# Compressed interaction network over gathered embeddings with a ReLU MLP top

A Trainium2 kernel in raw Bass, and a series of changes to it. Each change is traced through the code, then its result is given.

The kernel handles 512 samples in four chunks of 128: the compute engines unroll the first and last and run the middle two in a hardware loop, and the sync engine unrolls the first and loops over the other three. GPSIMD gathers embedding rows. ScalarE and VectorE split them into bf16 parts, TensorE transposes and spreads them, and the sync queue stores the rows to DRAM and reloads them broadcast into `x0b`. Layer 0 squares pairwise sums on ScalarE, while layers 1 and 2 multiply `x0b` by activations on VectorE and GPSIMD; all products pass through the rings `z_v`, `z_g` and `z_a` to TensorE, which accumulates in `acc`. ScalarE evicts `acc` through a ReLU, VectorE sums over the embedding dimension into `features`, and a three-layer MLP runs at the end. Explicit counting semaphores order the engines, and the `Plan` tables fix which engine makes each product and where side work is hooked in.

## The inputs

The reference program's inputs, by name, type and shape:

~~~text
dense_ctx: float32 [512, 16]
ids: int32 [512, 32]
tbl_0: float32 [1000, 16]
tbl_1: float32 [1250, 16]
tbl_2: float32 [125000, 16]
tbl_3: float32 [1000, 16]
tbl_4: float32 [1000, 16]
tbl_5: float32 [1000, 16]
tbl_6: float32 [1000, 16]
tbl_7: float32 [125000, 16]
tbl_8: float32 [1000, 16]
tbl_9: float32 [12500, 16]
tbl_10: float32 [12500, 16]
tbl_11: float32 [12500, 16]
tbl_12: float32 [1000, 16]
tbl_13: float32 [1000, 16]
tbl_14: float32 [1250, 16]
tbl_15: float32 [125000, 16]
tbl_16: float32 [1250, 16]
tbl_17: float32 [1250, 16]
tbl_18: float32 [1000, 16]
tbl_19: float32 [12500, 16]
tbl_20: float32 [125000, 16]
tbl_21: float32 [12500, 16]
tbl_22: float32 [1250, 16]
tbl_23: float32 [125000, 16]
tbl_24: float32 [125000, 16]
tbl_25: float32 [125000, 16]
tbl_26: float32 [1000, 16]
tbl_27: float32 [1000, 16]
tbl_28: float32 [1250, 16]
tbl_29: float32 [1000, 16]
tbl_30: float32 [1000, 16]
tbl_31: float32 [1250, 16]
W_top1: float32 [208, 512]
b_top1: float32 [512]
W_top2: float32 [512, 256]
b_top2: float32 [256]
W_top3: float32 [256, 1]
L0_rec_W0: float32 [32, 32, 64]
L0_rec_W1: float32 [32, 64, 64]
L0_rec_W2: float32 [32, 64, 64]
~~~

## The kernel

This version passes the check below.

~~~python
from contextlib import ExitStack
import concourse.bass as bass
from concourse import mybir
B, M, D, K = 512, 32, 16, 64
P = 128
NCH = B // P
GRP = 512
PAIR = 2 * GRP
COLS = P * D
NT0 = M // 2 // 4 + 1
NQ = NT0 - 1
NT = M * K // P
TG = 2
NG = NT // TG
AHEAD = 2
H1, H2 = 512, 256
RING_V = 5
RING_G = 2
RING_A = 2
class Plan:
    def __init__(self, phases, pool_tiles, gathers, l0_pair1, split, turn, spread, l0_pair0, sums):
        self.phases, self.pool_tiles = phases, pool_tiles
        self.gathers = gathers
        self.l0_pair1 = l0_pair1
        self.split, self.turn, self.spread = split, turn, spread
        self.l0_pair0 = l0_pair0
        self.sums = sums
        self.vector, self.pool = {}, {}
        v = g = 0
        for ph in phases:
            for t in range(NT):
                self.vector[ph, t], self.pool[ph, t] = v, g
                if self.by_pool(ph, t):
                    g += 1
                else:
                    v += 1
        self.vector_total, self.pool_total = v, g
    def by_pool(self, ph, t):
        return t in self.pool_tiles[ph]
    def vector_after(self, ph, t):
        return self.vector[ph, t] + (not self.by_pool(ph, t))
    def pool_after(self, ph, t):
        return self.pool[ph, t] + self.by_pool(ph, t)
WARM = 34
EARLY = 28
GATHERS_BEFORE = (6, 9)
BODY = Plan(phases=[(1, 0), (1, 1), (2, 0), (2, 1)],
            pool_tiles={(1, 0): (7, 13), (1, 1): (2, 5, 8, 11, 14), (2, 0): (2, 5, 8, 11, 14), (2, 1): (5, 11)},
            gathers={(1, 0): (9, 8), (1, 1): (0, 0, 0, 0, 0), (2, 0): (0, 0, 0, 0, 0)},
            l0_pair1=[((1, 0), t) for t in (0, 2, 4, 6, 8, 10)],
            split=[((1, 1), 11), ((1, 1), 14)], turn=((2, 0), 3), spread=[((2, 0), 9), ((2, 0), 11)],
            l0_pair0=[((2, 1), t) for t in (0, 2, 4, 6, 8, 10)],
            sums={((1, 0), 5): (0, 0), ((1, 1), 3): (0, 1), ((1, 1), 7): (1, 0), ((2, 0), 6): (1, 1),
                  ((2, 1), 6): (2, 0)})
FIRST = Plan(phases=[(1, 0), (2, 0), (1, 1), (2, 1)],
             pool_tiles={(1, 0): (8, 14), (2, 0): (3, 6, 9, 11, 14), (1, 1): (2, 5, 8, 11, 14), (2, 1): (5, 11)},
             gathers={(1, 0): (9, 8), (2, 0): (0, 0, 0, 0, 0), (1, 1): (0, 0, 0, 0, 0)},
             l0_pair1=[((1, 0), 2), ((1, 0), 4), ((1, 0), 6), ((1, 0), 8), ((2, 0), 0), ((2, 0), 0)],
             split=[((2, 0), 6), ((2, 0), 8)], turn=((2, 0), 10), spread=[((2, 0), 12), ((2, 0), 14)],
             l0_pair0=[((1, 1), 9), ((1, 1), 11), ((1, 1), 13), ((1, 1), 15), ((2, 1), 0), ((2, 1), 0)],
             sums={((1, 0), 5): (0, 0), ((2, 0), 6): (1, 0), ((2, 0), 9): (0, 1), ((1, 1), 6): (2, 0),
                   ((2, 1), 4): (1, 1)})
LAST = Plan(phases=BODY.phases,
            pool_tiles={(1, 0): (2, 5, 8, 11, 14), (1, 1): (2, 5, 8, 11, 14), (2, 0): (2, 5, 8, 11, 14),
                        (2, 1): (3, 6, 9, 12, 14)},
            gathers=None, l0_pair1=BODY.l0_pair1, split=[], turn=None, spread=[], l0_pair0=[], sums=BODY.sums)
SUM_BEFORE = ((1, 0), 3)
VN, GN = BODY.vector_total, BODY.pool_total
AN = 2 * NT0
assert VN % RING_V == 0 and GN % RING_G == 0 and AN % RING_A == 0
assert (FIRST.vector_total, FIRST.pool_total) == (VN, GN)
assert FIRST.phases[3] == BODY.phases[3] and FIRST.pool_tiles[2, 1] == BODY.pool_tiles[2, 1]
assert sum(sum(g) for g in FIRST.gathers.values()) == sum(sum(g) for g in BODY.gathers.values()) \
    == M - sum(GATHERS_BEFORE)
def cin_tower(nc, ids, tables, spread, w0, w0_t, w0_diag, w0_mh, w0_hm, w1, w2, w_top1, b_top1,
              w_top2, b_top2, w_top3, dense_t, out):
    f32, bf16, i32 = mybir.dt.float32, mybir.dt.bfloat16, mybir.dt.int32
    ALU, ACT, AX = mybir.AluOpType, mybir.ActivationFunctionType, mybir.AxisListType
    ctx = ExitStack()
    with ctx:
        def sb(name, shape, dt=f32):
            return ctx.enter_context(nc.sbuf_tensor(name, shape, dt))
        def ps(name, shape, dt=f32):
            return ctx.enter_context(nc.psum_tensor(name, shape, dt))
        def sem(name):
            return ctx.enter_context(nc.semaphore(name))
        x0_dram = nc.dram_tensor("x0_dram", (NCH, 2, M, PAIR), f32, kind="Internal").ap()
        x0b = sb("x0b", [P, 2, NT, PAIR])
        w1_sb = sb("w1_sb", [P, NT, K])
        w2_sb = sb("w2_sb", [P, NT, K])
        w0_sb = sb("w0_sb", [P, NT0, K])
        spread_sb = sb("spread_sb", [P, NT0 + 1, P], bf16)
        ids_all = sb("ids_all", [P, NCH, M], i32)
        ids_sb = sb("ids_sb", [P, M], i32)
        rows = sb("rows", [P, M, D])
        parts = sb("parts", [P, D, 4, M], bf16)
        parts_t = sb("parts_t", [P, COLS], bf16)
        x0_rows = sb("x0_rows", [2 * M, PAIR])
        x_pool = sb("x_pool", [P, 2, PAIR])
        z_v = sb("z_v", [P, RING_V, PAIR])
        z_g = sb("z_g", [P, RING_G, PAIR])
        z_a = sb("z_a", [P, RING_A, PAIR])
        x3 = sb("x3", [P, PAIR])
        features = sb("features", [P, 2, B])
        wt1_b = sb("wt1_b", [P, H1])
        b1_sb = sb("b1_sb", [P, H1 // P])
        b2_sb = sb("b2_sb", [P, H2 // P])
        d_part = x3[:, 0:P]
        early = x0b[:, 1, :, :].rearrange("p t c -> p (t c)")
        w0_all = early[0:M, 0:M * K]
        w0_all_t = early[0:M, M * K:2 * M * K]
        w0_sum = early[0:M, 2 * M * K:2 * M * K + K]
        w0_twice = early[0:M, 2 * M * K + K:2 * M * K + 2 * K]
        w0_add = early[:, 2 * M * K + 2 * K:2 * M * K + 2 * K + (NT0 - 1) * K].rearrange("p (t k) -> p t k", k=K)
        late = x0b[:, 0, :, :].rearrange("p t c -> p (t c)")
        wt1_a = late[:, 0:H1]
        wt2 = late[:, 3072:4096].rearrange("p (t n) -> p t n", n=H2)
        wt3 = late[:, 4096:4098]
        h1 = late[:, 5120:5120 + H1 // P * B].rearrange("p (t c) -> p t c", c=B)
        h2 = late[:, 7168:7168 + H2 // P * B].rearrange("p (t c) -> p t c", c=B)
        y_sb = late[:, 8192:8192 + P]
        acc = ps("acc", [P, 2, GRP])
        x_ps = ps("x_ps", [P, 2, PAIR])
        q_ps = ps("q_ps", [P, PAIR])
        turned = q_ps[:, :].bitcast(bf16)
        ids_in, ids_ready = sem("ids_in"), sem("ids_ready")
        consts_in, w0_in, w1_in, w2_in, top_in = (sem(n) for n in ("consts_in", "w0_in", "w1_in", "w2_in", "top_in"))
        zero_done, w0_step, w0_ready = sem("zero_done"), sem("w0_step"), sem("w0_ready")
        gathered = sem("gathered")
        part0_done, rest1_done, part1_done = sem("part0_done"), sem("rest1_done"), sem("part1_done")
        split_done = sem("split_done")
        turn_done, parts_t_done = sem("turn_done"), sem("parts_t_done")
        spread_done, x0_rows_done = sem("spread_done"), sem("x0_rows_done")
        x0_stored = [sem(f"x0_stored_{p}") for p in range(2)]
        x0b_in = [[sem(f"x0b_in_{p}_{g}") for g in range(NG)] for p in range(2)]
        q_ready = sem("q_ready")
        z_v_made, z_g_made, z_a_made = sem("z_v_made"), sem("z_g_made"), sem("z_a_made")
        z_v_free, z_g_free, z_a_free = sem("z_v_free"), sem("z_g_free"), sem("z_a_free")
        x_ps_done = [sem(f"x_ps_done_{p}") for p in range(2)]
        acts_out = [sem(f"acts_out_{p}") for p in range(2)]
        acts_free = [sem(f"acts_free_{p}") for p in range(2)]
        gathered_early = sem("gathered_early")
        top_b_in, part2_early = sem("top_b_in"), sem("part2_early")
        parts_t_first = sem("parts_t_first")
        x_ps_half = sem("x_ps_half")
        d_part_done = sem("d_part_done")
        mlp_mm, mlp_act, y_done, y_out = sem("mlp_mm"), sem("mlp_act"), sem("y_done"), sem("y_out")
        sp_step, pool_step = sem("sp_step"), sem("pool_step")
        def q_buffer(pair, j):
            return q_ps[:, :] if j % 2 == 1 else x_ps[:, pair, :]
        def layer0_z(n, first):
            return z_v[:, n % NQ, :] if first else z_a[:, n % RING_A, :]
        def all_gathered(c):
            return 16 * M * (c + 1) - 16 * EARLY
        def steps_at(hooks, ph, t):
            for at, step in hooks:
                if at == (ph, t):
                    step()
        block = ctx.enter_context(nc.Block())
        @block.sync
        def _(sp):
            def x0_round_trip(c, first):
                def store(p):
                    sp.wait_ge(x0_rows_done, 2 * c + p + 1)
                    sp.sem_inc(sp_step, 1)
                    sp.dma_start(x0_dram[c, p], x0_rows[M * p:M * p + M, :]).then_inc(x0_stored[p], 16)
                store(0)
                if not first:
                    store(1)
                for p in range(2):
                    sp.wait_ge(x0_stored[p], 16 * (c + 1))
                    sp.sem_inc(sp_step, 1)
                    if first and p == 1:
                        sp.wait_ge(w0_ready, 1)
                    for g in range(NG):
                        if first and (p, g) == (0, 2):
                            store(1)
                        if first and p * NG + g >= AHEAD:
                            sp.wait_ge(x0b_in[(p * NG + g - AHEAD) // NG][(g - AHEAD) % NG], 16 * TG)
                        if not first:
                            t = TG * g + TG - 1
                            sp.wait_ge(z_v_made, (c - 1) * VN + BODY.vector_after((2, p), t))
                            sp.sem_inc(sp_step, 1)
                            sp.wait_ge(z_g_made, (c - 1) * GN + BODY.pool_after((2, p), t))
                            sp.sem_inc(sp_step, 1)
                        for t in range(TG * g, TG * (g + 1)):
                            src = x0_dram[c, p, 2 * t:2 * t + 2, :]
                            src = src.rearrange("m (o n) -> m o n", o=1).to_broadcast([2, K, PAIR])
                            sp.dma_start(x0b[:, p, t, :], src).then_inc(x0b_in[p][g], 16)
            sp.dma_start(ids_all[:, :, :], ids.rearrange("(c p) f -> p c f", p=P)).then_inc(ids_in, 16)
            x0_round_trip(0, True)
            with sp.Fori(0, NCH - 1) as c:
                x0_round_trip(c + 1, False)
            sp.wait_ge(z_v_made, (NCH - 1) * VN + LAST.vector_after((2, 0), NT - 1))
            sp.wait_ge(z_g_made, (NCH - 1) * GN + LAST.pool_after((2, 0), NT - 1))
            sp.dma_start(wt1_a, w_top1[0:P, :]).then_inc(top_in, 16)
            sp.dma_start(wt2, w_top2.rearrange("(t p) n -> p t n", p=P)).then_inc(top_in, 16)
            sp.dma_start(wt3, w_top3).then_inc(top_in, 16)
            sp.wait_ge(y_done, 1)
            sp.dma_start(out.rearrange("(c b) o -> c (o b)", b=P), y_sb[0:P:P // NCH, :]).then_inc(y_out, 16)
            sp.wait_ge(y_out, 16)
        @block.gpsimd
        def _(pool):
            def start_gathers(c):
                if isinstance(c, int) and c == 0:
                    pool.wait_ge(ids_in, 16)
                    pool.tensor_copy(ids_sb[:, :], ids_all[:, 0, :]).then_inc(ids_ready, 1)
                    pool.wait_ge(ids_ready, 1)
                    return
                pool.wait_ge(gathered, all_gathered(c - 1))
                pool.tensor_copy(ids_sb[:, :], ids_all[:, bass.ds(c, 1), :].rearrange("p c f -> p (c f)"))\
                    .then_inc(ids_ready, 1)
                pool.wait_ge(ids_ready, c + 1)
                pool.sem_inc(pool_step, 1)
                pool.wait_ge(split_done, c)
                pool.sem_inc(pool_step, 1)
            def gather(f, done=gathered):
                pool.indirect_dma_start(rows[:, f, :], None, tables[f],
                                        bass.IndirectOffsetOnAxis(ids_sb[:, f:f + 1], 0)).then_inc(done, 16)
            def phase(ph, c, count, field, gathers=None):
                layer, p = ph
                for n, t in enumerate(count.pool_tiles[ph]):
                    for _ in range(gathers[n] if gathers else 0):
                        gather(field)
                        field += 1
                    if n == 0:
                        pool.wait_ge(acts_out[p], 3 * c + layer + p)
                    pool.wait_ge(x0b_in[p][t // TG], 16 * TG * (c + 1))
                    k = count.pool[ph, t]
                    pool.wait_ge(z_g_free, c * GN + k + 1)
                    pool.tensor_tensor(z_g[:, k % RING_G, :], x_pool[:, p, :], x0b[:, p, t, :],
                                       ALU.mult).then_inc(z_g_made, 1)
                return field
            def from_layer1(c, count, field):
                for ph in count.phases[:3]:
                    field = phase(ph, c, count, field, count.gathers and count.gathers[ph])
            start_gathers(0)
            for f in range(M):
                gather(f, gathered_early if f < EARLY else gathered)
            start_gathers(1)
            for f in range(sum(GATHERS_BEFORE)):
                gather(f)
            from_layer1(0, FIRST, sum(GATHERS_BEFORE))
            with pool.Fori(1, NCH - 1) as c:
                start_gathers(c + 1)
                field = phase((2, 1), c - 1, BODY, 0, GATHERS_BEFORE)
                from_layer1(c, BODY, field)
            phase((2, 1), NCH - 2, BODY, 0)
            from_layer1(NCH - 1, LAST, 0)
            phase((2, 1), NCH - 1, LAST, 0)
        @block.scalar
        def _(act):
            act.dma_start(spread_sb[:, :, :], spread.rearrange("t k p -> k t p")).then_inc(consts_in, 16)
            act.dma_start(w0_sb[:, 0:NT0 - 1, :], w0_mh.rearrange("(t p) k -> p t k", p=P)).then_inc(w0_in, 16)
            act.dma_start(w0_add, w0_hm.rearrange("(t p) k -> p t k", p=P)).then_inc(w0_in, 16)
            act.dma_start(w0_all, w0.rearrange("m h k -> m (h k)")).then_inc(w0_in, 16)
            act.dma_start(w0_all_t, w0_t.rearrange("m h k -> m (h k)")).then_inc(w0_in, 16)
            act.dma_start(w0_twice, w0_diag).then_inc(w0_in, 16)
            act.dma_start(w1_sb[:, :, :], w1.rearrange("(t p) k -> p t k", p=P)).then_inc(w1_in, 16)
            act.dma_start(w2_sb[:, :, :], w2.rearrange("(t p) k -> p t k", p=P)).then_inc(w2_in, 16)
            act.wait_ge(zero_done, 4)
            act.dma_start(wt1_b[0:K + D, :], w_top1[P:3 * K + D, :]).then_inc(top_b_in, 16)
            act.dma_start(features[K:K + D, 1, :], dense_t).then_inc(top_b_in, 16)
            act.dma_start(b1_sb[:, :], b_top1).then_inc(consts_in, 16)
            act.dma_start(b2_sb[:, :], b_top2).then_inc(consts_in, 16)
            def part0(lo=0, hi=M):
                act.activation(parts[:, :, 0, lo:hi].rearrange("p d m -> p m d"), rows[:, lo:hi, :],
                               ACT.Copy).then_inc(part0_done, 1)
            def part1(lo=0, hi=M):
                act.activation(parts[:, :, 1, lo:hi].rearrange("p d m -> p m d"), rows[:, lo:hi, :],
                               ACT.Copy).then_inc(part1_done, 1)
            def turn(c, p):
                act.wait_ge(turn_done, 2 * c + p + 1)
                act.activation(parts_t[:, p * PAIR:(p + 1) * PAIR], turned[:, p * PAIR:(p + 1) * PAIR],
                               ACT.Copy).then_inc(parts_t_done, 1)
            def save_x0(c, p):
                act.wait_ge(spread_done, 2 * c + p + 1)
                act.activation(x0_rows[M * p:M * p + M, :], q_ps[0:M, :], ACT.Copy).then_inc(x0_rows_done, 1)
            def squares(c, p):
                first = isinstance(c, int) and (c, p) == (0, 0)
                for t in range(NT0):
                    n = p * NT0 + t
                    if not first:
                        act.wait_ge(z_a_free, c * AN + n + 1)
                    elif t == NQ:
                        act.wait_ge(z_a_free, RING_A + 1)
                    if t < NQ:
                        act.wait_ge(q_ready, (c * 2 + p) * NQ + t + 1)
                        act.activation(layer0_z(n, first), q_buffer(p, t), ACT.Square).then_inc(z_a_made, 1)
                    else:
                        act.wait_ge(x0_rows_done, 2 * c + p + 1)
                        act.activation(layer0_z(n, first)[0:M, :], x0_rows[M * p:M * p + M, :],
                                       ACT.Square).then_inc(z_a_made, 1)
            def evict(layer, p, c, count=None):
                if layer == 0:
                    act.wait_ge(z_a_free, RING_A + c * AN + (p + 1) * NT0)
                else:
                    act.wait_ge(z_v_free, RING_V + c * VN + count.vector_after((layer, p), NT - 1))
                def relu(dst, half, groups=(0, 1)):
                    for grp in groups:
                        last = act.activation(dst[half * K:(half + 1) * K, grp * GRP:(grp + 1) * GRP],
                                              acc[grp * K:(grp + 1) * K, p, :], ACT.Relu)
                    return last
                if isinstance(c, int) and (c, layer, p) == (0, 0, 0):
                    relu(x_ps[:, p, :], 0, [0])
                    relu(x_ps[:, p, :], 1, [0]).then_inc(x_ps_done[p], 1)
                    act.wait_ge(x_ps_half, 1)
                elif layer < 2:
                    relu(x_ps[:, p, :], 0)
                    relu(x_ps[:, p, :], 1).then_inc(x_ps_done[p], 1)
                act.wait_ge(acts_free[p], 3 * c + layer + 1)
                if layer < 2:
                    relu(x_pool[:, p, :], 0)
                    relu(x_pool[:, p, :], 1).then_inc(acts_out[p], 1)
                else:
                    relu(x3, p).then_inc(acts_out[p], 1)
            act.sem_inc(acts_out[1], 1)
            act.wait_ge(gathered_early, 16 * EARLY)
            part0(0, EARLY)
            act.wait_ge(rest1_done, 1)
            part1(0, EARLY)
            act.wait_ge(gathered, all_gathered(0))
            part0(EARLY, M)
            act.wait_ge(rest1_done, 2)
            part1(EARLY, M)
            turn(0, 0)
            squares(0, 0)
            evict(0, 0, 0)
            def next_split(c):
                act.wait_ge(gathered, all_gathered(c + 1))
                part0()
                act.wait_ge(rest1_done, c + 3)
                part1()
            def next_x0(c):
                turn(c + 1, 0)
                turn(c + 1, 1)
                save_x0(c + 1, 0)
                save_x0(c + 1, 1)
            squares(0, 1)
            evict(1, 0, 0, FIRST)
            evict(0, 1, 0)
            next_split(0)
            act.wait_ge(x0_stored[1], 16)
            next_x0(0)
            evict(2, 0, 0, FIRST)
            squares(1, 0)
            evict(1, 1, 0, FIRST)
            evict(0, 0, 1)
            evict(2, 1, 0, FIRST)
            def chunk(c, count, last):
                squares(c, 1)
                evict(0, 1, c)
                evict(1, 0, c, count)
                if not last:
                    next_split(c)
                evict(1, 1, c, count)
                if not last:
                    next_x0(c)
                evict(2, 0, c, count)
                if not last:
                    squares(c + 1, 0)
                    evict(0, 0, c + 1)
                evict(2, 1, c, count)
            with act.Fori(1, NCH - 1) as c:
                chunk(c, BODY, False)
            chunk(NCH - 1, LAST, True)
            act.wait_ge(consts_in, 48)
            for n in range(H1 // P):
                act.wait_ge(mlp_mm, n + 1)
                act.activation(h1[:, n, :], x_ps[:, n // 2, (n % 2) * GRP:(n % 2 + 1) * GRP], ACT.Relu,
                               bias=b1_sb[:, n:n + 1]).then_inc(mlp_act, 1)
            for n in range(H2 // P):
                act.wait_ge(mlp_mm, H1 // P + n + 1)
                act.activation(h2[:, n, :], q_ps[:, n * GRP:(n + 1) * GRP], ACT.Relu,
                               bias=b2_sb[:, n:n + 1]).then_inc(mlp_act, 1)
            act.wait_ge(mlp_mm, (H1 + H2) // P + 1)
            act.activation(y_sb, acc[:, 0, 0:P], ACT.Copy).then_inc(y_done, 1)
        @block.vector
        def _(dve):
            dve.memset(parts[:, :, 3, :], 0.0).then_inc(zero_done, 1)
            dve.memset(w0_sb[:, NQ, :], 0.0).then_inc(zero_done, 1)
            dve.memset(wt1_b[K:P, :], 0.0).then_inc(zero_done, 1)
            dve.memset(features[K:P, 1, :], 0.0).then_inc(zero_done, 1)
            for p in range(2):
                dve.sem_inc(acts_free[p], 1)
            dve.wait_ge(w0_in, 80)
            w0_pairs = w0_sb[:, 0:NT0 - 1, :]
            dve.tensor_tensor(w0_pairs, w0_pairs, w0_add, ALU.add).then_inc(w0_step, 1)
            dve.tensor_tensor(w0_all, w0_all, w0_all_t, ALU.add).then_inc(w0_step, 1)
            dve.wait_ge(w0_step, 2)
            dve.tensor_scalar(w0_pairs, w0_pairs, 0.5, None, ALU.mult).then_inc(w0_step, 1)
            dve.tensor_reduce(w0_sum, w0_all.rearrange("m (h k) -> m k h", k=K), AX.X, ALU.add).then_inc(w0_step, 1)
            dve.tensor_scalar(w0_twice, w0_twice, 2.0, None, ALU.mult).then_inc(w0_step, 1)
            dve.wait_ge(w0_step, 5)
            twice = w0_sb[P - M:P, NT0 - 2, :]
            dve.tensor_scalar(twice, twice, 0.5, None, ALU.mult).then_inc(w0_step, 1)
            dve.wait_ge(zero_done, 2)
            dve.scalar_tensor_tensor(w0_sb[0:M, NT0 - 1, :], w0_sum, -0.5, w0_twice, ALU.mult,
                                     ALU.add).then_inc(w0_step, 1)
            dve.wait_ge(w0_step, 7)
            dve.sem_inc(w0_ready, 1)
            def split1(n, lo=0, hi=M):
                dve.wait_ge(part0_done, n)
                dve.tensor_tensor(rows[:, lo:hi, :], rows[:, lo:hi, :],
                                  parts[:, :, 0, lo:hi].rearrange("p d m -> p m d"),
                                  ALU.subtract).then_inc(rest1_done, 1)
            def split2(n, lo=0, hi=M):
                dve.wait_ge(part1_done, n)
                return dve.tensor_tensor(parts[:, :, 2, lo:hi].rearrange("p d m -> p m d"), rows[:, lo:hi, :],
                                         parts[:, :, 1, lo:hi].rearrange("p d m -> p m d"), ALU.subtract)
            def sums(layer, p, c):
                n = 3 * c + layer
                dve.wait_ge(acts_out[p], n + 1 + p)
                half = slice(K, P) if layer == 1 else slice(0, K)
                src = x3[p * K:(p + 1) * K, :] if layer == 2 else x_pool[half, p, :]
                src = src.rearrange("p (d b) -> p b d", b=P)
                dst = features[half, layer // 2, bass.ds(c * P, P)]
                if p == 0:
                    dve.tensor_reduce(dst, src, AX.X, ALU.add).then_inc(acts_free[p], 1)
                    return
                if not (isinstance(n, int) and n == 0):
                    dve.wait_ge(d_part_done, n)
                dve.tensor_reduce(d_part[half, :], src, AX.X, ALU.add).then_inc(acts_free[p], 1)
                dve.wait_ge(acts_free[p], n + 2)
                dve.tensor_tensor(dst, dst, d_part[half, :], ALU.add).then_inc(d_part_done, 1)
            def chunk(c, count, first, last):
                hooks = [(at, lambda lp=lp: sums(*lp, c)) for at, lp in count.sums.items()]
                if not first:
                    hooks.append((SUM_BEFORE, lambda: sums(2, 1, c - 1)))
                if not last:
                    hooks += [(count.split[0], lambda: split1(c + 3)),
                              (count.split[1], lambda: split2(c + 3).then_inc(split_done, 1))]
                for ph in count.phases:
                    layer, p = ph
                    for t in range(NT):
                        steps_at(hooks, ph, t)
                        if count.by_pool(ph, t):
                            continue
                        k = count.vector[ph, t]
                        if t == 0:
                            dve.wait_ge(x_ps_done[p], 2 * c + layer)
                        if count.vector[ph, TG * (t // TG)] == k:
                            dve.wait_ge(x0b_in[p][t // TG], 16 * TG * (c + 1))
                        dve.wait_ge(z_v_free, c * VN + k + 1)
                        dve.tensor_tensor(z_v[:, k % RING_V, :], x_ps[:, p, :], x0b[:, p, t, :],
                                          ALU.mult).then_inc(z_v_made, 1)
            split1(1, 0, EARLY)
            split2(1, 0, EARLY).then_inc(part2_early, 1)
            split1(2, EARLY, M)
            split2(2, EARLY, M).then_inc(split_done, 1)
            dve.wait_ge(turn_done, 2)
            dve.tensor_copy(parts_t[:, PAIR:COLS], turned[:, PAIR:COLS]).then_inc(parts_t_first, 1)
            for p in range(2):
                dve.wait_ge(spread_done, p + 1)
                dve.tensor_copy(x0_rows[M * p:M * p + M, :], x_ps[0:M, 1, :]).then_inc(x0_rows_done, 1)
            dve.wait_ge(z_a_free, RING_A + NT0)
            for half in range(2):
                last = dve.tensor_scalar(x_ps[half * K:(half + 1) * K, 0, GRP:PAIR], acc[K:P, 0, :], 0.0, None,
                                         ALU.max)
            last.then_inc(x_ps_half, 1)
            dve.wait_ge(x_ps_half, 1)
            chunk(0, FIRST, True, False)
            with dve.Fori(1, NCH - 1) as c:
                chunk(c, BODY, False, False)
            chunk(NCH - 1, LAST, False, True)
            sums(2, 1, NCH - 1)
        @block.tensor
        def _(pe):
            pe.wait_ge(consts_in, 48)
            pe.wait_ge(zero_done, 2)
            ident = spread_sb[:, NT0, :]
            pe.sem_inc(z_v_free, RING_V)
            pe.sem_inc(z_g_free, RING_G)
            pe.sem_inc(z_a_free, RING_A)
            def turn_parts(c):
                pe.wait_ge(split_done, c + 1)
                for p in range(2):
                    for d in range(p * D // 2, (p + 1) * D // 2):
                        last = pe.transpose(turned[:, d * P:(d + 1) * P],
                                            parts[:, d, :, :].rearrange("p k m -> p (k m)"), ident)
                    last.then_inc(turn_done, 1)
            def spread_to(dst, j, p):
                for n in range(2):
                    cols = slice(p * PAIR + n * GRP, p * PAIR + (n + 1) * GRP)
                    last = pe.matmul(dst[:, n * GRP:(n + 1) * GRP], spread_sb[:, j, :], parts_t[:, cols],
                                     start=True, stop=True)
                return last
            def spread_x0(c, p):
                if p == 0:
                    pe.wait_ge(parts_t_done, 2 * c + 1)
                else:
                    pe.wait_ge(x0_rows_done, 2 * c + 1)
                spread_to(q_ps[:, :], NQ, p).then_inc(spread_done, 1)
            def multiply(w, z, p, start, stop):
                for grp in range(2):
                    last = pe.matmul(acc[grp * K:(grp + 1) * K, p, :], w, z[:, grp * GRP:(grp + 1) * GRP],
                                     start=start, stop=stop)
                return last
            def layer0_steps(c, p):
                def first():
                    if p == 0:
                        pe.wait_ge(x0_rows_done, 2 * (c + 1))
                    else:
                        pe.wait_ge(z_a_made, c * AN + NT0)
                    for j in range(2):
                        spread_to(q_buffer(p, j), j, p).then_inc(q_ready, 1)
                    pe.wait_ge(acts_out[p], 3 * c + 1 if p else 3 * c)
                in_first = isinstance(c, int) and (c, p) == (0, 0)
                def tile(t):
                    n = p * NT0 + t
                    pe.wait_ge(z_a_made, c * AN + n + 1)
                    if t + 2 < NQ:
                        spread_to(q_buffer(p, t + 2), t + 2, p).then_inc(q_ready, 1)
                    multiply(w0_sb[:, t, :], layer0_z(n, in_first), p, t == 0, t == NT0 - 1).then_inc(z_a_free, 1)
                return [first] + [lambda t=t: tile(t) for t in range(NT0)]
            def chunk(c, count, last):
                hooks = list(zip(count.l0_pair1, layer0_steps(c, 1)))
                if not last:
                    hooks += [(count.turn, lambda: turn_parts(c + 1)), (count.spread[0], lambda: spread_x0(c + 1, 0)),
                              (count.spread[1], lambda: spread_x0(c + 1, 1))]
                    hooks += zip(count.l0_pair0, layer0_steps(c + 1, 0))
                for ph in count.phases:
                    layer, p = ph
                    w = (w1_sb, w2_sb)[layer - 1]
                    for t in range(NT):
                        steps_at(hooks, ph, t)
                        if t == 0:
                            pe.wait_ge(acts_out[p], 3 * c + layer + p)
                        if count.by_pool(ph, t):
                            k = count.pool[ph, t]
                            pe.wait_ge(z_g_made, c * GN + k + 1)
                            z, used = z_g[:, k % RING_G, :], z_g_free
                        else:
                            k = count.vector[ph, t]
                            pe.wait_ge(z_v_made, c * VN + k + 1)
                            z, used = z_v[:, k % RING_V, :], z_v_free
                        multiply(w[:, t, :], z, p, t == 0, t == NT - 1).then_inc(used, 1)
            pe.wait_ge(gathered_early, 16 * EARLY)
            for _ in range(WARM):
                pe.matmul(acc[:, 0, 0:P], ident, ident, start=True, stop=True)
            turn_parts(0)
            pe.wait_ge(parts_t_done, 1)
            spread_to(q_buffer(0, 0), 0, 0).then_inc(q_ready, 1)
            spread_to(x_ps[:, 1, :], NQ, 0).then_inc(spread_done, 1)
            pe.wait_ge(parts_t_first, 1)
            spread_to(q_buffer(0, 1), 1, 0).then_inc(q_ready, 1)
            pe.wait_ge(w0_ready, 1)
            for t, step in enumerate(layer0_steps(0, 0)[1:]):
                step()
                if t == 1:
                    pe.wait_ge(x0_rows_done, 1)
                    spread_to(x_ps[:, 1, :], NQ, 1).then_inc(spread_done, 1)
            pe.wait_ge(x0_rows_done, 2)
            pe.wait_ge(w1_in, 16)
            pe.wait_ge(w2_in, 16)
            chunk(0, FIRST, False)
            with pe.Fori(1, NCH - 1) as c:
                chunk(c, BODY, False)
            chunk(NCH - 1, LAST, True)
            def hidden1(n):
                return x_ps[:, n // 2, (n % 2) * GRP:(n % 2 + 1) * GRP]
            pe.wait_ge(top_in, 48)
            pe.wait_ge(top_b_in, 32)
            pe.wait_ge(d_part_done, 3 * NCH - 1)
            for n in range(H1 // P):
                pe.matmul(hidden1(n), wt1_a[:, n * P:(n + 1) * P], features[:, 0, :], start=True, stop=False)
            for done, cols in ((3 * NCH - 3, slice(0, B - P)), (3 * NCH, slice(B - P, B))):
                pe.wait_ge(d_part_done, done)
                for n in range(H1 // P):
                    last = pe.matmul(hidden1(n)[:, cols], wt1_b[:, n * P:(n + 1) * P], features[:, 1, cols],
                                     start=False, stop=cols.stop == B)
                    if cols.stop == B:
                        last.then_inc(mlp_mm, 1)
            for t in range(H1 // P):
                pe.wait_ge(mlp_act, t + 1)
                for n in range(H2 // P):
                    last = pe.matmul(q_ps[:, n * GRP:(n + 1) * GRP], wt2[:, t, n * P:(n + 1) * P], h1[:, t, :],
                                     start=(t == 0), stop=(t == H1 // P - 1))
                    if t == H1 // P - 1:
                        last.then_inc(mlp_mm, 1)
            pe.wait_ge(acts_out[0], 3 * NCH)
            for t in range(H2 // P):
                pe.wait_ge(mlp_act, H1 // P + t + 1)
                for c in range(NCH):
                    last = pe.matmul(acc[c * P // NCH:c * P // NCH + 1, 0, 0:P], wt3[:, t:t + 1],
                                     h2[:, t, c * P:(c + 1) * P], start=(t == 0), stop=(t == H2 // P - 1))
            last.then_inc(mlp_mm, 1)
def kernel(**inputs):
    import ml_dtypes
    import numpy as np
    import concourse.bacc as bacc
    from concourse.bass_utils import run_bass_kernel_spmd
    nc = bacc.Bacc("TRN2", target_bir_lowering=False, num_devices=1)
    arrays = {}
    def give(name, a):
        a = np.ascontiguousarray(a)
        arrays[name] = a
        return nc.dram_tensor(name, a.shape, mybir.dt.from_np(a.dtype), kind="ExternalInput").ap()
    row = np.arange(M * M // 2)
    m, h = row % M, (row % M + row // M + 1) % M
    part_field = np.arange(P)[:, None] % M
    spread = [(part_field == m[i:i + P]) + 1 * (part_field == h[i:i + P]) for i in range(0, len(row), P)]
    spread += [part_field == np.arange(P) % M, np.eye(P)]
    spread = np.stack(spread).astype(ml_dtypes.bfloat16)
    w0 = np.asarray(inputs["L0_rec_W0"])
    args = [
        give("ids", np.asarray(inputs["ids"])),
        [give(f"tbl_{f}", np.asarray(inputs[f"tbl_{f}"])) for f in range(M)],
        give("spread", spread),
        give("w0", w0),
        give("w0_t", w0.transpose(1, 0, 2)),
        give("w0_diag", w0[np.arange(M), np.arange(M)]),
        give("w0_mh", w0[m, h]),
        give("w0_hm", w0[h, m]),
        give("w1", np.asarray(inputs["L0_rec_W1"]).reshape(M * K, K)),
        give("w2", np.asarray(inputs["L0_rec_W2"]).reshape(M * K, K)),
        give("w_top1", np.asarray(inputs["W_top1"])),
        give("b_top1", np.asarray(inputs["b_top1"]).reshape(-1, P).T),
        give("w_top2", np.asarray(inputs["W_top2"])),
        give("b_top2", np.asarray(inputs["b_top2"]).reshape(-1, P).T),
        give("w_top3", np.asarray(inputs["W_top3"]).reshape(-1, P).T),
        give("dense_t", np.asarray(inputs["dense_ctx"]).T),
        nc.dram_tensor("y", (B, 1), mybir.dt.float32, kind="ExternalOutput").ap(),
    ]
    cin_tower(nc, *args)
    got = run_bass_kernel_spmd(nc, [arrays], core_ids=[0])
    return got.results[0]["y"]
~~~

## The check

Each version is built for the chip and then run in the instruction-level simulator with its race detector on. The run must end, and the outputs must be finite and agree with the reference within bounds. A version can fail by a data race (a PSUM bank conflict among them), a semaphore race, a deadlock, NaN or inf, wrong values, a read of memory that it has not written, or a refusal by the build. The simulator fills memory that was never written with NaN and refuses most reads of bytes that still belong to an earlier tile.

## Change 1, to the kernel above

This one passes the check and is taken as given; a later change starts from it.

~~~diff
--- before.py
+++ after.py
@@ -12,9 +12,8 @@
 NT = M * K // P
 TG = 2
 NG = NT // TG
-AHEAD = 2
 H1, H2 = 512, 256
-RING_V = 5
+RING_V = 4
 RING_G = 2
 RING_A = 2
 class Plan:
@@ -43,20 +42,20 @@
         return self.pool[ph, t] + self.by_pool(ph, t)
 WARM = 34
 EARLY = 28
-GATHERS_BEFORE = (6, 9)
+GATHERS_BEFORE = (5, 7)
 BODY = Plan(phases=[(1, 0), (1, 1), (2, 0), (2, 1)],
-            pool_tiles={(1, 0): (7, 13), (1, 1): (2, 5, 8, 11, 14), (2, 0): (2, 5, 8, 11, 14), (2, 1): (5, 11)},
-            gathers={(1, 0): (9, 8), (1, 1): (0, 0, 0, 0, 0), (2, 0): (0, 0, 0, 0, 0)},
+            pool_tiles={(1, 0): (7, 13), (1, 1): (3, 7, 11, 14), (2, 0): (3, 7, 11, 14), (2, 1): (5, 11)},
+            gathers={(1, 0): (7, 6), (1, 1): (4, 3, 0, 0), (2, 0): (0, 0, 0, 0)},
             l0_pair1=[((1, 0), t) for t in (0, 2, 4, 6, 8, 10)],
             split=[((1, 1), 11), ((1, 1), 14)], turn=((2, 0), 3), spread=[((2, 0), 9), ((2, 0), 11)],
             l0_pair0=[((2, 1), t) for t in (0, 2, 4, 6, 8, 10)],
             sums={((1, 0), 5): (0, 0), ((1, 1), 3): (0, 1), ((1, 1), 7): (1, 0), ((2, 0), 6): (1, 1),
                   ((2, 1), 6): (2, 0)})
 FIRST = Plan(phases=[(1, 0), (2, 0), (1, 1), (2, 1)],
-             pool_tiles={(1, 0): (8, 14), (2, 0): (3, 6, 9, 11, 14), (1, 1): (2, 5, 8, 11, 14), (2, 1): (5, 11)},
-             gathers={(1, 0): (9, 8), (2, 0): (0, 0, 0, 0, 0), (1, 1): (0, 0, 0, 0, 0)},
-             l0_pair1=[((1, 0), 2), ((1, 0), 4), ((1, 0), 6), ((1, 0), 8), ((2, 0), 0), ((2, 0), 0)],
-             split=[((2, 0), 6), ((2, 0), 8)], turn=((2, 0), 10), spread=[((2, 0), 12), ((2, 0), 14)],
+             pool_tiles={(1, 0): (13,), (2, 0): (4, 8, 11, 14), (1, 1): (2, 5, 8, 11, 14), (2, 1): (5, 11)},
+             gathers={(1, 0): (20,), (2, 0): (0, 0, 0, 0), (1, 1): (0, 0, 0, 0, 0)},
+             l0_pair1=[((1, 0), 7), ((1, 0), 9), ((1, 0), 11), ((1, 0), 13), ((2, 0), 0), ((2, 0), 0)],
+             split=[((2, 0), 3), ((2, 0), 5)], turn=((2, 0), 8), spread=[((2, 0), 11), ((2, 0), 13)],
              l0_pair0=[((1, 1), 9), ((1, 1), 11), ((1, 1), 13), ((1, 1), 15), ((2, 1), 0), ((2, 1), 0)],
              sums={((1, 0), 5): (0, 0), ((2, 0), 6): (1, 0), ((2, 0), 9): (0, 1), ((1, 1), 6): (2, 0),
                    ((2, 1), 4): (1, 1)})
@@ -102,10 +101,10 @@
         z_a = sb("z_a", [P, RING_A, PAIR])
         x3 = sb("x3", [P, PAIR])
         features = sb("features", [P, 2, B])
+        d_part = sb("d_part", [P, P])
         wt1_b = sb("wt1_b", [P, H1])
         b1_sb = sb("b1_sb", [P, H1 // P])
         b2_sb = sb("b2_sb", [P, H2 // P])
-        d_part = x3[:, 0:P]
         early = x0b[:, 1, :, :].rearrange("p t c -> p (t c)")
         w0_all = early[0:M, 0:M * K]
         w0_all_t = early[0:M, M * K:2 * M * K]
@@ -175,8 +174,6 @@
                     for g in range(NG):
                         if first and (p, g) == (0, 2):
                             store(1)
-                        if first and p * NG + g >= AHEAD:
-                            sp.wait_ge(x0b_in[(p * NG + g - AHEAD) // NG][(g - AHEAD) % NG], 16 * TG)
                         if not first:
                             t = TG * g + TG - 1
                             sp.wait_ge(z_v_made, (c - 1) * VN + BODY.vector_after((2, p), t))
@@ -282,8 +279,8 @@
                     n = p * NT0 + t
                     if not first:
                         act.wait_ge(z_a_free, c * AN + n + 1)
-                    elif t == NQ:
-                        act.wait_ge(z_a_free, RING_A + 1)
+                    elif t >= RING_V:
+                        act.wait_ge(z_a_free, RING_A + t - RING_V + 1)
                     if t < NQ:
                         act.wait_ge(q_ready, (c * 2 + p) * NQ + t + 1)
                         act.activation(layer0_z(n, first), q_buffer(p, t), ACT.Square).then_inc(z_a_made, 1)
~~~

## Change 2, to the kernel above

~~~diff
--- before.py
+++ after.py
@@ -175,8 +175,6 @@
                     for g in range(NG):
                         if first and (p, g) == (0, 2):
                             store(1)
-                        if first and p * NG + g >= AHEAD:
-                            sp.wait_ge(x0b_in[(p * NG + g - AHEAD) // NG][(g - AHEAD) % NG], 16 * TG)
                         if not first:
                             t = TG * g + TG - 1
                             sp.wait_ge(z_v_made, (c - 1) * VN + BODY.vector_after((2, p), t))
~~~

The change removes the sync engine's first-chunk wait on `x0b_in`, which held each group of `x0b` loads until the group `AHEAD` places earlier had landed. Two things are to be checked: whether each read of `x0b` is still covered by its own group's full `x0b_in` count, and whether loads into `x0b[:, 1]` begin only after the last use of `early`.

Each `x0b_in[p][g]` receives increments from only two loads per chunk, the tiles `TG * g` and `TG * g + 1`, which is 32 per chunk. VectorE waits for `16 * TG * (c + 1)` at the first vector tile of every group, and GPSIMD waits for the same count before every pool tile. In chunk 0 that is 32, the whole sum, so neither load can still be partly in flight. No reader relies on another group having landed. Chunk 1 adds to the same semaphore only after sync's `z_v_made` and `z_g_made` waits, which follow the chunk 0 reads. The first place holds with any number of groups in flight.

`early` is a view of `x0b[:, 1]`. Its four staging transfers, and the one into `w0_sb`, are awaited by `dve.wait_ge(w0_in, 80)`, and the seven VectorE instructions that use them raise `w0_step` to 7 before `dve.sem_inc(w0_ready, 1)`. The retained `sp.wait_ge(w0_ready, 1)` under `if first and p == 1:` stands before the whole loop over groups, so no load into pair 1 is issued while `early` is still in use.

Verdict: it passes the check.

Result: the version passed the check.

## Change 3, on top of change 1

This one passes the check and is taken as given; a later change starts from it.

~~~diff
--- before.py
+++ after.py
@@ -148,7 +148,7 @@
         def q_buffer(pair, j):
             return q_ps[:, :] if j % 2 == 1 else x_ps[:, pair, :]
         def layer0_z(n, first):
-            return z_v[:, n % NQ, :] if first else z_a[:, n % RING_A, :]
+            return z_v[:, n % RING_V, :] if first else z_a[:, n % RING_A, :]
         def all_gathered(c):
             return 16 * M * (c + 1) - 16 * EARLY
         def steps_at(hooks, ph, t):
~~~

## Change 4, to the kernel above

~~~diff
--- before.py
+++ after.py
@@ -149,7 +149,7 @@
         def q_buffer(pair, j):
             return q_ps[:, :] if j % 2 == 1 else x_ps[:, pair, :]
         def layer0_z(n, first):
-            return z_v[:, n % NQ, :] if first else z_a[:, n % RING_A, :]
+            return z_v[:, n % RING_V, :] if first else z_a[:, n % RING_A, :]
         def all_gathered(c):
             return 16 * M * (c + 1) - 16 * EARLY
         def steps_at(hooks, ph, t):
@@ -282,8 +282,8 @@
                     n = p * NT0 + t
                     if not first:
                         act.wait_ge(z_a_free, c * AN + n + 1)
-                    elif t == NQ:
-                        act.wait_ge(z_a_free, RING_A + 1)
+                    elif t >= RING_V:
+                        act.wait_ge(z_a_free, RING_A + t - RING_V + 1)
                     if t < NQ:
                         act.wait_ge(q_ready, (c * 2 + p) * NQ + t + 1)
                         act.activation(layer0_z(n, first), q_buffer(p, t), ACT.Square).then_inc(z_a_made, 1)
~~~

The change indexes the first chunk's `layer0_z` by `RING_V` instead of `NQ`, and makes the first-chunk `z_a_free` wait in `squares` apply from `t >= RING_V`. Two things are to be checked: whether each `Square` write to a `z_v` slot follows the last read of that slot, and whether all partitions that `multiply` reads at `t == NQ` hold finite, written values.

In the first chunk with `p` 0, `n` equals `t` and runs from 0 to 4. `RING_V` is 5, so `n % RING_V` gives slots 0, 1, 2, 3 and 4, each used once. The condition `t >= RING_V` is never true, and no `z_a_free` wait is emitted. None is needed for reuse: no slot is written twice here, and VectorE's first products in `z_v` come only after `dve.wait_ge(z_a_free, RING_A + NT0)`, when all five multiplies are done.

At `t` 4 ScalarE writes `layer0_z(n, first)[0:M, :]`, which is 32 partitions of slot 4. TensorE's `tile(4)` then calls `multiply(w0_sb[:, t, :], layer0_z(n, in_first), ...)`, whose moving operand is all 128 partitions of that slot. VectorE has not begun its chunk and the earlier squares went to slots 0 to 3, so nothing has ever written partitions 32 to 127 of slot 4. The zeroed rows of `w0_sb[:, NQ, :]` do not prevent the read, and zero times NaN is NaN. The first layer-0 accumulation therefore reads unwritten bytes of `z_v`.

Verdict: it reads memory that it has not written, or goes out of bounds.

Result: the version read memory that it had not written, or went out of bounds.

~~~text
RuntimeError: Attempt to read data for sbuf tensor z_v (id: 18) accessed memory that's partially uninitialized
~~~

## Change 5, to the kernel above

~~~diff
--- before.py
+++ after.py
@@ -13,6 +13,7 @@
 TG = 2
 NG = NT // TG
 AHEAD = 2
+HOLD = 2
 H1, H2 = 512, 256
 RING_V = 5
 RING_G = 2
@@ -42,7 +43,8 @@
     def pool_after(self, ph, t):
         return self.pool[ph, t] + self.by_pool(ph, t)
 WARM = 34
-EARLY = 28
+STEPS = (0, 12, 28, M)
+EARLY = STEPS[1]
 GATHERS_BEFORE = (6, 9)
 BODY = Plan(phases=[(1, 0), (1, 1), (2, 0), (2, 1)],
             pool_tiles={(1, 0): (7, 13), (1, 1): (2, 5, 8, 11, 14), (2, 0): (2, 5, 8, 11, 14), (2, 1): (5, 11)},
~~~

The change adds the constants `HOLD` and `STEPS` and sets `EARLY` to `STEPS[1]`, which moves the first chunk's early field boundary from 28 to 12. Two things are to be checked: whether `gathered_early` and `all_gathered` count exactly the gathers that each reader needs, and whether the two ranges of `part0`, `split1`, `part1` and `split2` fill `parts` before `turn_parts(0)` reads it.

GPSIMD's first loop now sends fields 0 to 11 to `gathered_early` and the other 20 to `gathered`. ScalarE and TensorE wait for `16 * EARLY` = 192, the whole sum of the twelve early gathers. `all_gathered(0)` becomes 512 - 192 = 320, exactly 20 gathers. `start_gathers(c)` awaits `all_gathered(c - 1)` before the next chunk's gathers are issued, so no later transfer can make up a count that an earlier one still owes. The later thresholds grow by 512, one chunk of 32. `HOLD` has no reader.

ScalarE and VectorE both take their ranges from `EARLY`: first 0 to 12, then 12 to 32, which together cover all 32 fields. The handshakes count calls, not fields: `part0_done`, `rest1_done` and `part1_done` reach 1 and then 2. Of the two `split2` calls here, `split2(2, EARLY, M)` alone raises `split_done`, and it follows `split2(1, 0, EARLY)` in VectorE's in-order queue; its `part1_done` wait of 2 covers both ScalarE ranges. `turn_parts(0)` waits for `split_done` 1, and the fourth part was zeroed before `pe.wait_ge(zero_done, 2)` passed. `parts` is complete when TensorE reads it.

Verdict: it passes the check.

Result: the version passed the check.

## Change 6, on top of change 3

~~~diff
--- before.py
+++ after.py
@@ -105,6 +105,7 @@
         wt1_b = sb("wt1_b", [P, H1])
         b1_sb = sb("b1_sb", [P, H1 // P])
         b2_sb = sb("b2_sb", [P, H2 // P])
+        d_part = x3[:, 0:P]
         early = x0b[:, 1, :, :].rearrange("p t c -> p (t c)")
         w0_all = early[0:M, 0:M * K]
         w0_all_t = early[0:M, M * K:2 * M * K]
~~~

The change adds a line that rebinds `d_part` to `x3[:, 0:P]` after its own SBUF tensor is allocated, so `sums` works in columns of `x3`. Two things are to be checked: whether `evict` writes `x3` only when no `d_part` value there is still needed, and whether `sums` writes `d_part` only over `x3` values that have already been reduced.

`evict` writes `x3[0:64]` for pair 0 and `x3[64:128]` for pair 1, and in both cases first waits until TensorE has consumed every vector tile of that phase. In chunk 0 these counts are 4 + 27 = 31 and 4 + 52 = 56. `sums(0, 1)`, whose `d_part` is `x3[0:64, 0:P]`, is hooked at `((2, 0), 9)`, before VectorE's last products of phase (2, 0). `sums(1, 1)`, using `x3[64:128, 0:P]`, is hooked at `((2, 1), 4)`, before the last of (2, 1). In `BODY` and `LAST` both hooks come earlier still. `sums(2, 1)` of a chunk before the last runs at `SUM_BEFORE`, in phase (1, 0) of the next chunk, ahead of that chunk's phase (2, 0). VectorE's queue is strict FIFO, so each add that reads `d_part` precedes the products that release `evict`.

In the other direction, `sums(2, 1)` reads `x3[64:128]` and puts its partial sum in `x3[0:64, 0:P]`. `sums(2, 0)` of the same chunk has already reduced those rows: it comes before VectorE's last products of phase (2, 1), which `evict` awaits through TensorE before it raises the `acts_out[1]` count that `sums(2, 1)` waits for. The next `sums(0, 1)` and `sums(1, 1)` wait for `d_part_done` `n`, so the preceding add is complete, and by then `sums(2, 1)` has reduced rows 64 to 127. No live `x3` value is overwritten.

Verdict: it passes the check.

Result: the version passed the check.
